# A change to a kernel

A Trainium2 kernel in Tile. Each change is traced through the code before it is run; then its result is given, and at the end why.

## The inputs

From the reference program:

~~~python
kernel_name = 'mk_conv_seq_d1_conv_nchw384_a830e4'
def setup_inputs(seed: int = 0):
    np.random.seed(seed)
    _w = jnp.asarray
    def _rec_inputs():
        import jax
        import jax.numpy as jnp
        _gk = jax.random.key(seed)
        x = -0.0005058 + 1 * jax.random.normal(jax.random.fold_in(_gk, 1), (4, 384, 48, 48), jnp.float32)
        return x
    x = _rec_inputs()
    def _L0_conv_setup():
        import jax, jax.numpy as jnp
        import numpy as np
        from jax import lax
        DIM = 384
        NUM_HEADS = 8
        HEAD_DIM = DIM // NUM_HEADS
        KS = 7
        LN_EPS = 1e-06
        BN_EPS = 1e-05
        def _layernorm(t, g, b):
            mu = jnp.mean(t, axis=-1, keepdims=True)
            var = jnp.mean(jnp.square(t - mu), axis=-1, keepdims=True)
            return (t - mu) * lax.rsqrt(var + LN_EPS) * g + b
        key = jax.random.key(seed)
        ks = jax.random.split(key, 8)
        B, C, H, W = (4, DIM, 48, 48)
        x = jax.random.normal(ks[0], (B, C, H, W), dtype=jnp.float32)
        conv_w = jax.random.normal(ks[1], (C, 1, KS, KS), dtype=jnp.float32) * (1.0 / KS)
        bn_gamma = jnp.ones((C,), jnp.float32)
        bn_beta = jnp.zeros((C,), jnp.float32)
        bn_mean = jnp.zeros((C,), jnp.float32)
        bn_var = jnp.ones((C,), jnp.float32)
        ln_gamma = jnp.ones((C,), jnp.float32)
        ln_beta = jnp.zeros((C,), jnp.float32)
        qkv_w = jax.random.normal(ks[2], (3 * C, C), dtype=jnp.float32) * C ** (-0.5)
        qkv_b = jnp.zeros((3 * C,), jnp.float32)
        proj_w = jax.random.normal(ks[3], (C, C), dtype=jnp.float32) * C ** (-0.5)
        proj_b = jnp.zeros((C,), jnp.float32)
        return dict(x=x, conv_w=conv_w, bn_gamma=bn_gamma, bn_beta=bn_beta, bn_mean=bn_mean, bn_var=bn_var, ln_gamma=ln_gamma, ln_beta=ln_beta, qkv_w=qkv_w, qkv_b=qkv_b, proj_w=proj_w, proj_b=proj_b)
    _L0_conv_all = _L0_conv_setup()
    _L0_conv_in = {k: v for k, v in _L0_conv_all.items() if k in ('conv_w', 'bn_gamma', 'bn_beta', 'bn_mean', 'bn_var', 'ln_gamma', 'ln_beta', 'qkv_w', 'qkv_b', 'proj_w', 'proj_b', )}
    del _L0_conv_all
    return {
        "x": x,
        "L0_conv_conv_w": _L0_conv_in["conv_w"],
        "L0_conv_bn_gamma": _L0_conv_in["bn_gamma"],
        "L0_conv_bn_beta": _L0_conv_in["bn_beta"],
        "L0_conv_bn_mean": _L0_conv_in["bn_mean"],
        "L0_conv_bn_var": _L0_conv_in["bn_var"],
        "L0_conv_ln_gamma": _L0_conv_in["ln_gamma"],
        "L0_conv_ln_beta": _L0_conv_in["ln_beta"],
        "L0_conv_qkv_w": _L0_conv_in["qkv_w"],
        "L0_conv_qkv_b": _L0_conv_in["qkv_b"],
        "L0_conv_proj_w": _L0_conv_in["proj_w"],
        "L0_conv_proj_b": _L0_conv_in["proj_b"],
    }
~~~

## The kernel

This version passes the check below. Parts that the changes do not touch are left out, as marked.

~~~python
from collections import deque
from contextlib import ExitStack
from itertools import chain, cycle
import concourse.bass as bass
import concourse.tile as tile
from concourse import mybir
from concourse.masks import make_identity
from concourse._compat import with_exitstack
F32 = mybir.dt.float32
AF = mybir.ActivationFunctionType
ALU = mybir.AluOpType
AX = mybir.AxisListType
P = 128
NH = 8
HD = 48
KS = 7
LN_EPS = 1e-6
BN_EPS = 1e-5
SAFE = 1e15
RG = 8
BATCH = 6
NSLOT = 12
X_SLOTS = 4, 7
OUT_SLOTS = 5, 8, 10
PE_TAPS = 10
def segments(a: bass.AP):
    heads = a[0:288].rearrange("(c h d) f -> h d c f", c=3, h=2)
    tails = a[288:384].rearrange("(h c r) f -> h r c f", h=2, c=3)
    return [(0, heads[0]), (48, tails[0]), (64, heads[1]), (112, tails[1])]
# ... lines 30 to 46 left out
):
    nc = tc.nc
    B, C, N = x.shape
    W = 48
    H = N // W
    CC = C // P
    G = RG * W
    NG = N // G
    NB = G // P
    NP = NH // 2
    KB = N // P
    SCALE = float(HD) ** -0.5
    HA = HD + 1
    NT = B * NG
    PAD = KS // 2
    const = ctx.enter_context(tc.tile_pool(name="const", bufs=1))
    big = ctx.enter_context(tc.tile_pool(name="big", bufs=1))
    work = ctx.enter_context(tc.tile_pool(name="work", bufs=2))
    dram = ctx.enter_context(tc.tile_pool(name="dram", bufs=2, space=bass.MemoryType.DRAM))
    ps_r = ctx.enter_context(tc.tile_pool(name="ps_r", bufs=3, space=bass.MemoryType.PSUM))
    ps_o = ctx.enter_context(tc.tile_pool(name="ps_o", bufs=1, space=bass.MemoryType.PSUM))
    ps_m = ctx.enter_context(tc.tile_pool(name="ps_m", bufs=1, space=bass.MemoryType.PSUM))
    engines = {mybir.EngineType.PE, mybir.EngineType.DVE, mybir.EngineType.Activation}
    ctx.enter_context(tc.manual_schedule(engines=engines))
    def ring():
        return ps_r.tile([P, 2, 512], F32, tag="r", name="r")
    def bank():
        return ps_m.tile([P, 512], F32, tag="m", name="m")
    def over_chunks(a):
        return a.rearrange("p (o g) -> p o g", o=1).to_broadcast([P, CC, G])
    def load_packed(dst, src, queue=nc.sync, tails=None):
        for p0, piece in segments(src):
            by = tails if tails and p0 % 64 else queue
            by.dma_start(out=dst[p0 : p0 + piece.shape[0]], in_=piece)
    xn = {}
    def load_x(b, g, queue=nc.sync):
        t = big.tile([P, CC, G], F32, tag=f"xn{g}", name=f"xn{b}_{g}")
        load_packed(t, x[b, :, g * G : (g + 1) * G], queue)
        xn[b, g] = t
    slabs = {}
    def load_slab(b, g, tails=None):
        first, end = max(0, g * RG - PAD), min(H, (g + 1) * RG + PAD)
        t = work.tile([P, CC, (RG + 2 * PAD) * W], F32, tag="slab", name=f"slab{b}_{g}")
        load_packed(t[:, :, 0 : (end - first) * W], x[b, :, first * W : end * W], tails=tails)
        slabs[b, g] = (t, first, end)
    loads = ExitStack()
    loads.enter_context(tc.manual_schedule(engines={mybir.EngineType.SP}))
    nc.scalar.preload_act_table_set("natural_log_exp_and_others")
    T0 = KS * KS
    natural = const.tile([P, CC, T0 + 3], F32, tag="natural", name="natural")
    norms = const.tile([P, 6, CC], F32, tag="norms", name="norms")
    vec = const.tile([P, CC, T0 + 3], F32, tag="vec", name="vec")
    cw, shift, gain, beta = vec[:, :, 0:T0], vec[:, :, T0], vec[:, :, T0 + 1], vec[:, :, T0 + 2]
    inv = const.tile([P, CC], F32, tag="inv", name="inv")
    neg_half = const.tile([P, CC], F32, tag="neg_half", name="neg_half")
    qk_vec = const.tile([P, 2, CC], F32, tag="qk_vec", name="qk_vec")
    vbp = const.tile([P, CC, 1], F32, tag="vbp", name="vbp")
    pb = const.tile([P, CC], F32, tag="pb", name="pb")
    ident = const.tile([P, P], F32, tag="ident", name="ident")
    mean_w = const.tile([P, P], F32, tag="mean_w", name="mean_w")
    eps = const.tile([P, 1], F32, tag="eps", name="eps")
    nc.gpsimd.memset(neg_half, -0.5)
    nc.sync.dma_start(out=norms[:, 0:4], in_=bn)
    nc.sync.dma_start(out=norms[:, 4:6], in_=ln)
    taps_in = big.tile([P, CC, T0], F32, tag="kt0", name="taps_in")
    nc.sync.dma_start(out=taps_in, in_=conv_w)
    load_slab(0, 0)
    load_x(0, 0, nc.scalar)
    nc.gpsimd.tensor_scalar_add(inv, norms[:, 3], BN_EPS)
    nc.gpsimd.tensor_tensor(inv, inv, neg_half, ALU.pow)
    make_identity(nc, ident)
    nc.gpsimd.memset(mean_w, 1.0 / C)
    nc.gpsimd.memset(eps, LN_EPS)
    nc.vector.tensor_copy(natural[:, :, T0 + 1 :], norms[:, 4:6].rearrange("p v c -> p c v"))
    nc.vector.tensor_mul(inv, inv, norms[:, 0])
    nc.vector.tensor_mul(natural[:, :, T0], norms[:, 2], inv)
    nc.vector.tensor_sub(natural[:, :, T0], norms[:, 1], natural[:, :, T0])
    for c in range(CC):
        nc.vector.tensor_scalar(
            natural[:, c, 0:T0], taps_in[:, c], inv[:, c : c + 1], None, ALU.mult
        )
    queues = cycle((nc.scalar, nc.gpsimd))
    for c in range(CC):
        for r, n, first in ((0, HD, 0), (64, HD, 1), (48, 16, 6), (112, 16, 7)):
            head = first + 2 * c if first < 6 else first
            ch = head * HD + (16 * c if first >= 6 else 0)
            while n:
                part = min(n, P - ch % P)
                next(queues).dma_start(
                    out=vec[r : r + part, c, :],
                    in_=natural[ch % P : ch % P + part, ch // P, :],
                )
                r, n, ch = r + part, n - part, ch + part
    w_qk = const.tile([P, CC, 2, CC, P], F32, tag="w_qk", name="w_qk")
    w_v = const.tile([P, CC, C], F32, tag="w_v", name="w_v")
    w_o = const.tile([P, CC, C], F32, tag="w_o", name="w_o")
    diagonals = [
        work.tile([P, 2, C], F32, tag="pt", name="pt", bufs=9) for _ in range(PE_TAPS * CC // 6)
    ]
    staged = [
        big.tile([P, CC, C], F32, tag=f"k{NG - 1 - i}", name=f"staged{i}") for i in range(2)
    ]
    load_packed(w_v, qkv_wT[:, 2 * C :])
    load_packed(staged[1], qkv_wT[:, C : 2 * C])
    load_x(0, 1)
    load_packed(staged[0], qkv_wT[:, 0:C])
    for g in range(2, NG):
        load_x(0, g)
    with nc.allow_non_contiguous_dma(reason="a few vectors, once"):
# ... lines 156 to 166 left out
    taps = sorted(range(KS * KS), key=lambda t: (abs(t // KS - PAD), abs(t % KS - PAD)))
    accs = {}
    def window(slab, a, g, first, end, c, tap):
        dy, dx = tap // KS - PAD, tap % KS - PAD
        r0, r1 = max(g * RG, -dy), min((g + 1) * RG, H - dy)
        c0, c1 = max(0, -dx), min(W, W - dx)
        if r0 >= r1:
            return None
        img = slab[:, c, : (end - first) * W].rearrange("p (h w) -> p h w", w=W)
        a = a.rearrange("p (h w) -> p h w", w=W)
        return (
            img[:, r0 + dy - first : r1 + dy - first, c0 + dx : c1 + dx],
            a[:, r0 - g * RG : r1 - g * RG, c0:c1],
        )
    def conv_ops(t):
        b, g = divmod(t, NG)
        if t + 1 < NT:
            load_slab(*divmod(t + 1, NG))
        slab, first, end = slabs[b, g]
        acc = work.tile([P, CC, G], F32, tag="acc", name=f"acc{t}")
        accs[t] = acc
        if t == 0:
            nc.vector.memset(acc, 0.0)
        for tap in taps if t else taps[PE_TAPS:]:
            for c in range(CC):
                part = window(slab, acc[:, c, :], g, first, end, c, tap)
                if not part:
                    continue
                src, dst = part
                weight = cw[:, c, tap : tap + 1]
                if tap == taps[0]:
                    nc.vector.tensor_scalar(
                        dst, src, weight, shift[:, c : c + 1], ALU.mult, ALU.add
                    )
                else:
                    nc.vector.scalar_tensor_tensor(dst, src, weight, dst, ALU.mult, ALU.add)
                yield
    def diagonal(c, i):
        n = c * PE_TAPS + i
        return diagonals[n // 6].rearrange("p i f -> p (i f)")[:, n % 6 * P : n % 6 * P + P]
    def make_diagonals():
        for c in range(CC):
            for i, tap in enumerate(taps[:PE_TAPS]):
                nc.scalar.mul(diagonal(c, i), ident, cw[:, c, tap : tap + 1])
    def first_products(dst, c):
        slab, first, end = slabs[0, 0]
        for i, tap in enumerate(taps[:PE_TAPS]):
            src, part = window(slab, dst, 0, first, end, c, tap)
            nc.tensor.matmul(
                part, lhsT=diagonal(c, i), rhs=src, start=i == 0, stop=i == PE_TAPS - 1
            )
    def spare(t, s, half):
        b, g = divmod(t, NG)
        other = 0.0
        if b + 1 < B and g:
            other += {(3, 1): 2.0, (4, 1): 2.1, (5, 1): 2.0, (8, 0): 2.5}.get((s, half), 0.0)
        if t:
            other += {(2, 0): 0.7, (4, 1): 1.4}.get((s, half), 0.0)
            other += 0.6 if half and s in OUT_SLOTS else 0.0
        if t + 1 < NT:
            first, second = norm_slots(t)
            other += {
                (first - 1, 1): 2.0,
                (first, 1): 2.1,
                (first + 1, 1): 2.0,
                (second + 1, 0): 4.4,
            }.get((s, half), 0.0)
        return max(0.0, 4.0 - other)
    def norm_slots(t):
        return (6, 9) if t else (7, 10)
    points, room = [], []
    for t in range(NT):
        if t % NG == 0 and t:
            points += [("kv", t, g, h) for g in range(NG) for h in range(2)]
            room += [4.0, 2.0, 4.0, 2.0, 4.0, 2.0, 4.0, 4.0, 2.0, 4.0, 4.0, 4.0]
# ... lines 242 to 255 left out
    def convolve(*point):
        for t in share[point]:
            if t not in streams:
                streams[t] = conv_ops(t)
            next(streams[t], None)
    def chunk_sum(src):
        s = work.tile([P, G], F32, tag="sum", name="sum")
        nc.vector.tensor_add(s, src[:, 0, :], src[:, 1, :])
        nc.vector.tensor_add(s, s, src[:, 2, :])
        return s
    def spread_mean(s):
        m = bank()
        nc.tensor.matmul(m[:, :G], lhsT=mean_w, rhs=s, start=True, stop=True)
        return m
    def centre(src, m):
        nc.vector.tensor_sub(src, src, over_chunks(m[:, :G]))
    def squares(src):
        sq = work.tile([P, CC, G], F32, tag="sq", name="sq", bufs=1)
        nc.scalar.activation(sq, src, AF.Square)
        return sq
    def inverse_root(m):
        y = work.tile([P, G], F32, tag="y", name="y", bufs=1)
        u = work.tile([P, G], F32, tag="u", name="u", bufs=1)
        nc.scalar.activation(u, m[:, :G], AF.Ln, bias=eps)
        nc.scalar.activation(y, u, AF.Exp, scale=-0.5)
        nc.scalar.activation(u, y, AF.Square)
        return m, y, u
    few = G // 32
    def sum_out(src):
        s = chunk_sum(src)
        blocks = work.tile([P, G], F32, tag="u", name="blocks", bufs=1)
        part = work.tile([P, few], F32, tag="part", name="part")
        parts = dram.tile([32, 4, few], F32, tag="parts", name="parts")
        four = work.tile([P, 4 * few], F32, tag="four", name="four")
        nc.vector.transpose(blocks, s)
        nc.vector.tensor_reduce(
            part, blocks.rearrange("p (k i) -> p k i", i=32), AX.X, ALU.add
        )
        nc.sync.dma_start(out=parts.rearrange("i q k -> q i k"), in_=part)
        nc.sync.dma_start(
            out=four,
            in_=parts.rearrange("i q k -> i (q k)")
            .rearrange("(o i) f -> o i f", o=1)
            .to_broadcast([4, 32, 4 * few]),
        )
        return four
    def sum_in(four):
        s = work.tile([P, few], F32, tag="few", name="few")
        nc.vector.tensor_reduce(
            s, four.rearrange("p (q k) -> p k q", k=few), AX.X, ALU.add
        )
        return s
    def spread(s):
        y = work.tile([P, G], F32, tag="y", name="y", bufs=1)
        nc.vector.transpose(
            y, s.rearrange("p (k i) -> p k i", i=1).to_broadcast([P, few, 32])
        )
        return y
    def centre_by(src, four):
        y = spread(sum_in(four))
        nc.vector.scalar_tensor_tensor(src, over_chunks(y), -1.0 / C, src, ALU.mult, ALU.add)
    def variance(four):
        s = sum_in(four)
        nc.vector.tensor_scalar(s, s, 1.0 / C, LN_EPS, ALU.mult, ALU.add)
        return s
    def few_root(v):
        y = work.tile([P, few], F32, tag="few_y", name="few_y")
        u = work.tile([P, few], F32, tag="few_u", name="few_u")
        nc.scalar.activation(u, v, AF.Ln)
        nc.scalar.activation(y, u, AF.Exp, scale=-0.5)
        nc.scalar.activation(u, y, AF.Square)
        return v, y, u
    def few_newton(v, y, u):
        nc.vector.tensor_mul(u, u, v)
        nc.vector.scalar_tensor_tensor(u, u, -1.0, y, ALU.add, ALU.mult)
        nc.vector.scalar_tensor_tensor(y, u, -0.5, y, ALU.mult, ALU.add)
        return spread(y)
    def newton(m, y, u):
        nc.vector.scalar_tensor_tensor(u, m[:, :G], eps, u, ALU.add, ALU.mult)
        nc.vector.scalar_tensor_tensor(u, u, -1.0, y, ALU.add, ALU.mult)
        nc.vector.scalar_tensor_tensor(y, u, -0.5, y, ALU.mult, ALU.add)
        return y
    def project(dst, weights, src, n=G):
        for c in range(CC):
            nc.tensor.matmul(dst, lhsT=weights(c), rhs=src(c), start=c == 0, stop=c == CC - 1)
    def gather_tails(dst, src):
        for c in range(CC):
            for r in (0, 64):
                nc.sync.dma_start(
                    out=dst[r + 16 * c : r + 16 * c + 16], in_=src[r + HD : r + 64, c, :]
                )
    keys, values = {}, {}
    def keys_values(b, g):
        src = xn[b, g]
        k = big.tile([P, CC, G], F32, tag=f"k{g}", name=f"k{b}_{g}")
        k3 = big.tile([P, G], F32, tag=f"kt{g}", name=f"kt{b}_{g}")
        v = big.tile([P, NB, NH, HA], F32, tag=f"v{g}", name=f"v{b}_{g}")
        keys[b, g], values[b, g] = (k, k3), v
        nc.gpsimd.memset(v[:, :, :, HD:HA], 1.0)
        for u0 in range(-NB, CC, 2):
            r = ring()
            for j in range(2):
                u = u0 + j
                if u >= 0:
                    project(r[:, j, :G], lambda c: w_qk[:, c, 1, u, :], lambda c: src[:, c, :])
                else:
                    blk = u + NB
                    project(
                        r[:, j, :C],
                        lambda c: src[:, c, blk * P : (blk + 1) * P],
                        lambda c: w_v[:, c, :],
                    )
            for j in range(2):
                u = u0 + j
                if u >= 0:
                    nc.scalar.activation(
                        k[:, u, :], r[:, j, :G], AF.Identity, bias=qkb[:, 1, u : u + 1]
                    )
                else:
                    nc.scalar.copy(
                        v[:, u + NB, :, 0:HD], r[:, j, :C].rearrange("p (h d) -> p h d", d=HD)
                    )
            if u == CC - 1:
                gather_tails(k3, k)
            yield
    qkb = const.tile([P, 2, CC], F32, tag="qkb", name="qkb")
    bias = dram.tile([C, CC], F32, tag="bias", name="bias", bufs=1)
    rows = [None] * CC
    def shift_rows(some):
        r = ring() if len(some) > 1 else None
        for j, i in enumerate(some):
            rows[i] = bank()[0:1, :C] if r is None else r[0:1, j, :C]
            project(
                rows[i],
                lambda c: beta[:, c : c + 1],
                lambda c: staged[i][:, c, :] if i < 2 else w_v[:, c, :],
            )
    def copy_rows(some, row):
        for i in some:
            nc.scalar.copy(row[0:1, :, i], rows[i])
    def scale_values():
        for c in range(CC):
            nc.scalar.mul(w_v[:, c], w_v[:, c], gain[:, c : c + 1])
    def scale_rows(i, c):
        heads = staged[i][:, c, 0:288].rearrange("p (u h d) -> p u h d", h=2, d=HD)
        tails = staged[i][:, c, 288:384].rearrange("p (h u r) -> p h u r", h=2, r=16)
        for h in range(2):
            w = w_qk[:, c, i, :, 64 * h : 64 * h + 64]
            nc.scalar.mul(w[:, :, 0:HD], heads[:, :, h, :], gain[:, c : c + 1])
            nc.scalar.mul(w[:, :, HD:64], tails[:, h, :, :], gain[:, c : c + 1])
    def bias_columns():
        columns = const.tile([P, CC, 3], F32, tag="columns", name="columns")
        with nc.allow_non_contiguous_dma(reason="a few vectors, once"):
            load_packed(columns, bias)
        for i in range(2):
            nc.vector.tensor_add(qkb[:, i, :], qk_vec[:, i, :], columns[:, :, i])
        nc.vector.tensor_add(qkb[:, 0, :], qkb[:, 0, :], beta)
        nc.vector.tensor_add(vbp, vbp, columns[:, :, 2:3])
    def output_bias():
        m = bank()
        for co in range(CC):
            project(
                m[:, co : co + 1],
                lambda c: w_o[:, c, co * P : (co + 1) * P],
                lambda c: vbp[:, c, :],
            )
        nc.vector.tensor_add(pb, pb, m[:, 0:CC])
    queries = {}
    def query_step(t, u, m=None):
        b, g = divmod(t, NG)
        if u == 0:
            q = work.tile([P, CC, G], F32, tag="q", name=f"q{t}")
            q3 = work.tile([P, G], F32, tag="qt", name=f"qt{t}")
            queries[t] = q, q3
        q = queries[t][0]
        m = bank() if m is None else m
        project(m[:, :G], lambda c: w_qk[:, c, 0, u, :], lambda c: xn[b, g][:, c, :])
        nc.scalar.activation(q[:, u, :], m[:, :G], AF.Identity, bias=qkb[:, 0, u : u + 1])
    def query_end(t, rs):
        acc = accs.pop(t)
        q, q3 = queries[t]
        nc.vector.tensor_mul(acc, acc, over_chunks(rs))
        for c in range(CC):
            nc.vector.scalar_tensor_tensor(
                q[:, c, :], acc[:, c, :], gain[:, c : c + 1], q[:, c, :], ALU.mult, ALU.add
            )
        gather_tails(q3, q)
    sums = ps_o.tile([P, 512], F32, tag="o", name="o")
    outputs = {}
    ended = []
    def pair_end():
        if not ended:
            return
        t, p = ended.pop()
        if p == 0:
            ao = work.tile([P, CC, G], F32, tag="ao", name=f"ao{t}")
            ao3 = work.tile([P, G], F32, tag="aot", name=f"aot{t}", bufs=1)
            den = dram.tile([NH, G], F32, tag="den", name=f"den{t}")
            outputs[t] = ao, ao3, den
        ao, ao3, den = outputs[t]
        dst = ao[:, p, :] if p < CC else ao3
        final = t == NT - 1
        if final and p == 0:
            nc.gpsimd.memset(ao, 0.0)
            nc.gpsimd.memset(ao3, 0.0)
        for j in range(2):
            r = 64 * j
            if final and j:
                nc.vector.tensor_copy(dst[r : r + HA], sums[r : r + HA, :G])
            else:
                nc.scalar.copy(dst[r : r + HA], sums[r : r + HA, :G])
            nc.sync.dma_start(out=den[2 * p + j : 2 * p + j + 1], in_=dst[r + HD : r + HA])
        if p == NP - 1 and not final:
            for c in range(CC):
                for r in (0, 64):
                    nc.sync.dma_start(
                        out=ao[r + HD : r + 64, c, :], in_=ao3[r + 16 * c : r + 16 * c + 16]
                    )
    def reciprocals(t, h0, h1):
        few = NH * G // P
        n = (h1 - h0) * G // few
        rd = work.tile([P, few], F32, tag="rd", name="rd")[0:n]
        nc.sync.dma_start(
            out=rd, in_=outputs[t][2][h0:h1].rearrange("h (k f) -> (h k) f", f=few)
        )
        nc.vector.reciprocal(rd, rd)
        for bound, op in ((SAFE, ALU.is_le), (1 / SAFE, ALU.is_ge)):
            nc.vector.scalar_tensor_tensor(inside[0:n], rd, bound, inside[0:n], op, ALU.mult)
        return rd
    def divide(t, n=NH):
        rb = work.tile([P, CC, G], F32, tag="rb", name="rb", bufs=1)
        rden = dram.tile([NH, G], F32, tag="rden", name=f"rden{t}")
# ... lines 488 to 504 left out
    def load_residual(t):
        b, g = divmod(t, NG)
        xr = work.tile([P, CC, G], F32, tag="xr", name=f"xr{t}", bufs=1)
        nc.sync.dma_start(
            out=xr, in_=x[b, :, g * G : (g + 1) * G].rearrange("(c p) n -> p c n", p=P)
        )
        residuals[t] = xr
    def output_step(t, co):
        ao = outputs[t][0]
        m = bank()
        project(m[:, :G], lambda c: w_o[:, c, co * P : (co + 1) * P], lambda c: ao[:, c, :])
        finish(t, co, m[:, :G])
    def finish(t, co, m):
        b, g = divmod(t, NG)
        xr = residuals[t]
        nc.vector.scalar_tensor_tensor(
            xr[:, co, :], m, pb[:, co : co + 1], xr[:, co, :], ALU.add, ALU.add
        )
        nc.sync.dma_start(
            out=out[b, co * P : (co + 1) * P, g * G : (g + 1) * G], in_=xr[:, co, :]
        )
    weighing = []
    def scores(t, s):
# ... lines 528 to 531 left out
        for kb in range(k0, k0 + BATCH):
# ... lines 533 to 541 left out
            pt = work.tile([P, 2, G], F32, tag="pt", name="pt", bufs=9)
# ... lines 543 to 547 left out
    def weigh():
        t, p, batch = weighing.pop(0)
        for kb, pt in batch:
            for j in range(2):
                r = 64 * j
                nc.tensor.matmul(
                    sums[r : r + HA, :G],
                    lhsT=values[t // NG, kb // NB][:, kb % NB, 2 * p + j, :],
                    rhs=pt[:, j, :],
                    start=kb == 0,
                    stop=kb == KB - 1,
                )
        if batch[-1][0] == KB - 1:
            ended.append((t, p))
    streams[1] = conv_ops(1)
    early = chain(conv_ops(0), streams[1])
    def convolve_first(n):
        for _ in range(n):
            next(early, None)
    r = ring()
    products = r[:, 0, :G], r[:, 1, :G], sums[:, :G]
    def add_products(c):
        a = accs[0][:, c, :]
        nc.vector.scalar_tensor_tensor(a, products[c], shift[:, c : c + 1], a, ALU.add, ALU.add)
    make_diagonals()
    first_products(products[0], 0)
    convolve_first(14)
    src = xn[0, 0]
    m = spread_mean(chunk_sum(src))
    convolve_first(3)
    centre(src, m)
    row = work.tile([P, C, CC], F32, tag="rb", name="row", bufs=1)
    shift_rows((2,))
    first_products(products[1], 1)
    sq = squares(src)
    copy_rows((2,), row)
    scale_values()
    convolve_first(4)
    m = spread_mean(chunk_sum(sq))
    root = inverse_root(m)
    shift_rows((1, 0))
    copy_rows((1, 0), row)
    nc.sync.dma_start(out=bias.rearrange("(o c) i -> o c i", o=1), in_=row[0:1])
    convolve_first(4)
    nc.vector.tensor_mul(src, src, over_chunks(newton(*root)))
    for c in range(CC):
        scale_rows(1, c)
    add_products(0)
    add_products(1)
    convolve_first(2)
    s = chunk_sum(xn[0, 1])
    for g in range(NG):
        making = keys_values(0, g)
        src = xn[0, g + 1] if g + 1 < NG else accs[0]
        m = spread_mean(s)
        centre(src, m)
        sq = squares(src)
        next(making)
        convolve_first(3)
        m = spread_mean(chunk_sum(sq))
        root = inverse_root(m)
        if g == 0:
            bias_columns()
        next(making)
        if g == NG - 1:
            r, r2 = ring(), ring()
            for u, m in enumerate((r[:, 0], r[:, 1], r2[:, 0])):
                query_step(0, u, m)
        convolve_first(7)
        rs = newton(*root)
        if g + 1 < NG:
            nc.vector.tensor_mul(src, src, over_chunks(rs))
        else:
            query_end(0, rs)
        next(making)
        if g == 0:
            first_products(products[2], 2)
        if g < CC:
            scale_rows(0, g)
        convolve_first(6)
        if g == 1:
            add_products(2)
        if g + 2 <= NG:
            s = chunk_sum(xn[0, g + 2] if g + 2 < NG else accs[0])
    for t in range(NT):
        b, g = divmod(t, NG)
        if g == 0 and b:
            weigh()
            pair_end()
            src = xn[b, NG - 1]
            for gk in range(NG):
                making = keys_values(b, gk)
                next(making)
                if gk == 4:
                    rs = few_newton(*root)
                    nc.vector.tensor_mul(src, src, over_chunks(rs))
                convolve("kv", t, gk, 0)
                next(making)
                if gk == 3:
                    root = few_root(variance(four))
                convolve("kv", t, gk, 1)
                if gk == 0:
                    four = sum_out(src)
                if gk == 1:
                    centre_by(src, four)
                if gk == 2:
                    four = sum_out(sq)
                next(making)
                if gk == 1:
                    sq = squares(src)
        following = t + 1 < NT
        coming = None
        sent = {}
        first, second = norm_slots(t)
        for s in range(NSLOT):
            scores(t, s)
            if s == 2 and t:
                rb = divide(t - 1)
            if s == 0 and not following:
                ending = big.tile([P, CC, G], F32, tag="xn0", name="ending")
                nc.gpsimd.memset(ending[:, 0, :], 0.0)
                for j in range(2):
                    r = 64 * j
                    nc.sync.dma_start(
                        out=ending[r : r + HD, 0, :], in_=proj_wT[(6 + j) * HD : (7 + j) * HD]
                    )
                    nc.gpsimd.tensor_copy(
                        ending[:, 1, r : r + 64], ident[:, r + HD : r + HA].to_broadcast([P, 64])
                    )
            if s == NSLOT - 1 and not following:
                load_residual(t)
                rb = divide(t, 6)
            if s == X_SLOTS[1] + 1 and coming is not None:
                rs = few_newton(*root)
                nc.vector.tensor_mul(coming, coming, over_chunks(rs))
            if s == second + 1 and following:
                query_end(t + 1, few_newton(*root))
            if s == X_SLOTS[0] + 1 and coming is not None:
                sq = squares(coming)
            if s == first + 1 and following:
                sq = squares(accs[t + 1])
            if (s == X_SLOTS[1] and coming is not None) or (s == second and following):
                v = variance(sent.pop("x" if s == X_SLOTS[1] else "local"))
            convolve("slot", t, s, 0)
            if s == 0:
                if t:
                    load_residual(t - 1)
                if b + 1 < B:
                    load_x(b + 1, g)
                    coming = xn[b + 1, g - 1] if g else None
            if s < CC and following:
                query_step(t + 1, s)
            if t == 0 and s == CC:
                output_bias()
            if s in OUT_SLOTS and t:
                output_step(t - 1, OUT_SLOTS.index(s))
            if weighing[0][0] != t or s:
                weigh()
            if (s == X_SLOTS[1] and coming is not None) or (s == second and following):
                root = few_root(v)
            convolve("slot", t, s, 1)
            if s == X_SLOTS[0] and coming is not None:
                centre_by(coming, sent.pop("x"))
            if s == first and following:
                centre_by(accs[t + 1], sent.pop("local"))
            if s == OUT_SLOTS[0] - 1 and t:
                ao = outputs[t - 1][0]
                nc.vector.tensor_mul(ao, ao, rb)
            if s == NSLOT - 1 and not following:
                ao = outputs[t][0]
                nc.vector.tensor_mul(ao, ao, rb)
            if s == X_SLOTS[0] - 1 and coming is not None:
                sent["x"] = sum_out(coming)
            if s == first - 1 and following:
                sent["local"] = sum_out(accs[t + 1])
            if s == X_SLOTS[0] + 1 and coming is not None:
                sent["x"] = sum_out(sq)
            if s == first + 1 and following:
                sent["local"] = sum_out(sq)
    weigh()
    pair_end()
    ao, ao3, _ = outputs[NT - 1]
    r, r2 = ring(), ring()
    parts = r[:, 0, :G], r[:, 1, :G], r2[:, 0, :G]
    def first_six(co):
        for c in range(CC):
            nc.tensor.matmul(
                parts[co],
                lhsT=w_o[:, c, co * P : (co + 1) * P],
                rhs=ao[:, c, :],
                start=c == 0,
                stop=False,
            )
    def last_two(co):
        nc.tensor.matmul(
            parts[co],
            lhsT=ending[:, 0, co * P : (co + 1) * P],
            rhs=ao3,
            start=False,
            stop=True,
        )
# ... lines 749 to 764 left out
def conv_attention(tc: tile.TileContext, *args):
    nc = tc.nc
    few = NH * RG * 48 // P
    with tc.tile_pool(name="keep", bufs=1) as keep:
        inside = keep.tile([P, few], F32, tag="inside", name="inside")
        outside = keep.tile([P, few], F32, tag="outside", name="outside")
        ones = keep.tile([P, 1], F32, tag="ones_col", name="ones_col")
        total = keep.tile([1, 1], F32, tag="total", name="total")
        flag = keep.tile([1, 1], mybir.dt.int32, tag="flag", name="flag")
# ... lines 774 to 776 left out
        def count(m):
            nc.vector.tensor_scalar(outside, inside, 0.5, None, ALU.is_lt)
            counts.append(m[0:1, :few])
            nc.tensor.matmul(counts[0], lhsT=ones, rhs=outside, start=True, stop=True)
        def decide():
            nc.vector.tensor_reduce(total, counts[0], AX.X, ALU.add)
            nc.vector.tensor_copy(flag, total)
# ... lines 784 to 802 left out
):
    nc = tc.nc
    B, C, N = x.shape
    W = 48
    H = N // W
    CC = C // P
    G = RG * W
    NG = N // G
    NB = G // P
    NP = NH // 2
    KB = N // P
    SCALE = float(HD) ** -0.5
    HA = HD + 1
    KP = 64 + HA
    const = ctx.enter_context(tc.tile_pool(name="const", bufs=1))
    work = ctx.enter_context(tc.tile_pool(name="work", bufs=2))
    kv = ctx.enter_context(tc.tile_pool(name="kv", bufs=NG + 1))
    ps_s = ctx.enter_context(tc.tile_pool(name="ps_s", bufs=2, space=bass.MemoryType.PSUM))
    ps_o = ctx.enter_context(tc.tile_pool(name="ps_o", bufs=1, space=bass.MemoryType.PSUM))
    ps_m = ctx.enter_context(tc.tile_pool(name="ps_m", bufs=3, space=bass.MemoryType.PSUM))
    def psum():
        return ps_m.tile([P, 512], F32, tag="m", name="pm")
    x_tiles = {}
    def load_x(b):
        t = const.tile([P, CC, N], F32, tag="x", name=f"x{b}")
        for c in range(CC):
            nc.sync.dma_start(out=t[:, c, :], in_=x[b, c * P : (c + 1) * P, :])
        x_tiles[b] = t
    load_x(0)
    ident = const.tile([P, P], F32, tag="ident", name="ident")
    make_identity(nc, ident)
    neg_half = const.tile([P, NB], F32, tag="neg_half", name="neg_half")
    nc.gpsimd.memset(neg_half, -0.5)
    def load(name, src, shape):
        t = const.tile(shape, F32, tag=name, name=name)
        nc.scalar.dma_start(out=t, in_=src)
        return t
    cw = load("cw", conv_w, [P, CC, KS * KS])
# ... lines 841 to 844 left out
    ln_p = const.tile([P, 2, NP], F32, tag="ln_p", name="ln_p")
    qkb = const.tile([P, 2, NP], F32, tag="qkb", name="qkb")
    nc.gpsimd.memset(ln_p, 0.0)
    nc.gpsimd.memset(qkb, 0.0)
    ones = const.tile([1, NP], F32, tag="ones", name="ones")
# ... lines 850 to 856 left out
    w_qk = const.tile([P, CC, 2, NH, 64], F32, tag="w_qk", name="w_qk")
    w_v = const.tile([P, CC, C], F32, tag="w_v", name="w_v")
    w_o = const.tile([P, CC, C], F32, tag="w_o", name="w_o")
    nc.gpsimd.memset(w_qk, 0.0)
    for c in range(CC):
        rows = qkv_wT[c * P : (c + 1) * P, :]
# ... lines 863 to 869 left out
    inv = const.tile([P, CC], F32, tag="inv", name="inv")
    shift = const.tile([P, CC], F32, tag="shift", name="shift")
# ... lines 872 to 878 left out
    def normalized(src, dst):
        xt = work.tile([P, NB, C], F32, tag="xt", name="xt")
        st = work.tile([P, NB, nc.vector.BN_STATS_DIM], F32, tag="st", name="st")
        mv = work.tile([P, NB, nc.vector.BN_AGGR_DIM], F32, tag="mv", name="mv")
        rs = work.tile([P, NB], F32, tag="rs", name="rs")
# ... lines 884 to 907 left out
    def x_normalized(b, g):
        xs = x_tiles[b]
        kept = {}
        def dst(xt, blk):
            kept["xn"] = xt
            return xt[:, blk, :].rearrange("p (h d) -> p h d", d=HD)
# ... lines 914 to 916 left out
        xnT = work.tile([P, CC, G], F32, tag="xnT", name="xnT")
# ... lines 918 to 931 left out
        return xnT
    def pair_projection(xnT, which, p, dst):
        ps = psum()
        for c in range(CC):
            nc.tensor.matmul(
                ps[:, :G],
                lhsT=w_qk[:, c, which, 2 * p : 2 * p + 2, :].rearrange("p h d -> p (h d)"),
                rhs=xnT[:, c, :],
                start=c == 0,
                stop=c == CC - 1,
            )
        nc.scalar.activation(dst, ps[:, :G], AF.Identity, bias=qkb[:, which, p : p + 1])
    keys, values = {}, {}
    def kv_part(b, g):
        xnT = yield from x_normalized(b, g)
        k = kv.tile([P, NP, G], F32, tag="k", name=f"k{b}_{g}")
        v = kv.tile([P, NB, NH, HA], F32, tag="v", name=f"v{b}_{g}")
# ... lines 949 to 969 left out
    taps = sorted(range(KS * KS), key=lambda t: t != KS * KS // 2)
    queries, residuals = {}, {}
    def q_part(b, g):
        xs = x_tiles[b]
        xr = work.tile([P, CC, G], F32, tag="xr", name=f"xr{b}_{g}")
        nc.gpsimd.tensor_copy(xr, xs[:, :, g * G : (g + 1) * G])
        residuals[b, g] = xr
        acc = work.tile([P, CC, G], F32, tag="acc", name="acc", bufs=1)
# ... lines 978 to 997 left out
        lt = work.tile([P, NB, NH, 64], F32, tag="lt", name="lt", bufs=1)
# ... lines 999 to 1005 left out
        for p in range(NP):
            q = work.tile([P, G], F32, tag="q", name=f"q{b}_{g}_{p}", bufs=2 * NP)
# ... lines 1008 to 1022 left out
    def max_part(b, g, p):
        q = queries[b, g][p]
        part = work.tile([P, 2 * NB, NG], F32, tag="part", name="part")
# ... lines 1026 to 1040 left out
        neg = work.tile([P, 2 * NB], F32, tag="neg", name="neg")
        nc.vector.tensor_reduce(neg, part, AX.X, ALU.max, negate=True)
        tp = psum()
        nc.tensor.transpose(tp[: 2 * NB, :P], neg, ident)
        negT = work.tile([2 * NB, P], F32, tag="negT", name="negT")
# ... lines 1046 to 1054 left out
    def pair_output(b, g, p, osb):
        if p == 0:
            outputs[b, g] = work.tile([P, NB, NH, HD], F32, tag="ao", name="ao", bufs=1)
# ... lines 1058 to 1066 left out
        rden = work.tile([P, NB, 2, 1], F32, tag="rden", name="rden")
# ... lines 1068 to 1074 left out
    def group_output(b, g):
        ao = outputs.pop((b, g))
        xr = residuals.pop((b, g))
        aoT = work.tile([P, CC, G], F32, tag="aoT", name="aoT", bufs=1)
# ... lines 1079 to 1106 left out
    def advance(n):
        for _ in range(n):
            while behind:
                try:
                    next(behind[0])
                    break
                except StopIteration:
                    behind.popleft()
            else:
                return
    def finish():
        while behind:
            advance(1)
    def attention(b, g, p, ahead, units):
        q = queries[b, g][p]
        o = ps_o.tile([P, 512], F32, tag="o", name="o")
        osb = work.tile([P, G], F32, tag="osb", name="osb")
        nc.gpsimd.memset(osb[32:64, :], 0.0)
        def weigh(kb, pt):
            for j in range(2):
                r = 64 * j
                nc.tensor.matmul(
                    o[r : r + HA, :G],
                    lhsT=values[b, kb // NB][:, kb % NB, 2 * p + j, :],
                    rhs=pt[:, j, :],
                    start=kb == 0,
                    stop=kb == KB - 1,
                )
        last = None
        for kb in range(KB):
            s = ps_s.tile([P, 2, 512], F32, tag="s", name="s")
# ... lines 1138 to 1147 left out
            pt = work.tile([P, 2, G], F32, tag="pt", name="pt", bufs=3)
# ... lines 1149 to 1169 left out
        for _ in max_part(b, 0, 0):
# ... lines 1171 to 1193 left out
def kernel(**inputs):
# ... lines 1195 to 1198 left out
    B, C, H, W = x.shape
    def given(name):
        return np.asarray(inputs["L0_conv_" + name])
    def by_channel(*names):
        return np.stack([given(n) for n in names]).reshape(len(names), -1, P).transpose(2, 0, 1)
    def by_pair(v):
        return v.reshape(-1, NH // 2, 2, HD).transpose(2, 3, 0, 1)
    qkv_b = given("qkv_b")
    ln = np.stack([given("ln_gamma"), given("ln_beta")])
# ... lines 1208 to 1221 left out
    for name, a in laid.items():
        a = np.ascontiguousarray(a)
        arrays[f"in_{name}_dram"] = a
        args.append(
            nc.dram_tensor(
# ... lines 1227 to 1229 left out
    args.append(nc.dram_tensor("out_0_dram", (B, C, H * W), F32, kind="ExternalOutput").ap())
# ... lines 1231 to 1235 left out
~~~

## The check

Each version is built for the chip and then run in the instruction-level simulator with its race detector on. The run must end, and the outputs must be finite and agree with the reference within bounds. A version can fail by a data race, a semaphore race, a deadlock, NaN or inf, wrong values, a read of memory that it has not written, or a refusal by the build. The simulator fills memory that was never written with NaN and refuses most reads of bytes that still belong to an earlier tile. Tile gives a tile its slot at its first write; tiles of one tag take their slots in the order in which the code first writes them, while other ready work may be reordered; a deadlock over slots is found when the kernel is built.

## Change 1, to the kernel above

~~~diff
--- before.py
+++ after.py
@@ -79,9 +79,9 @@
             by = tails if tails and p0 % 64 else queue
             by.dma_start(out=dst[p0 : p0 + piece.shape[0]], in_=piece)
     xn = {}
-    def load_x(b, g, queue=nc.sync):
+    def load_x(b, g):
         t = big.tile([P, CC, G], F32, tag=f"xn{g}", name=f"xn{b}_{g}")
-        load_packed(t, x[b, :, g * G : (g + 1) * G], queue)
+        load_packed(t, x[b, :, g * G : (g + 1) * G])
         xn[b, g] = t
     slabs = {}
     def load_slab(b, g, tails=None):
@@ -90,7 +90,9 @@
         load_packed(t[:, :, 0 : (end - first) * W], x[b, :, first * W : end * W], tails=tails)
         slabs[b, g] = (t, first, end)
     loads = ExitStack()
-    loads.enter_context(tc.manual_schedule(engines={mybir.EngineType.SP}))
+    loads.enter_context(
+        tc.manual_schedule(engines={mybir.EngineType.SP, mybir.EngineType.Pool})
+    )
     nc.scalar.preload_act_table_set("natural_log_exp_and_others")
     T0 = KS * KS
     natural = const.tile([P, CC, T0 + 3], F32, tag="natural", name="natural")
@@ -106,17 +108,17 @@
     mean_w = const.tile([P, P], F32, tag="mean_w", name="mean_w")
     eps = const.tile([P, 1], F32, tag="eps", name="eps")
     nc.gpsimd.memset(neg_half, -0.5)
-    nc.sync.dma_start(out=norms[:, 0:4], in_=bn)
-    nc.sync.dma_start(out=norms[:, 4:6], in_=ln)
-    taps_in = big.tile([P, CC, T0], F32, tag="kt0", name="taps_in")
-    nc.sync.dma_start(out=taps_in, in_=conv_w)
-    load_slab(0, 0)
-    load_x(0, 0, nc.scalar)
-    nc.gpsimd.tensor_scalar_add(inv, norms[:, 3], BN_EPS)
-    nc.gpsimd.tensor_tensor(inv, inv, neg_half, ALU.pow)
     make_identity(nc, ident)
     nc.gpsimd.memset(mean_w, 1.0 / C)
     nc.gpsimd.memset(eps, LN_EPS)
+    nc.sync.dma_start(out=norms[:, 0:4], in_=bn)
+    nc.scalar.dma_start(out=norms[:, 4:6], in_=ln)
+    taps_in = big.tile([P, CC, T0], F32, tag="kt0", name="taps_in")
+    nc.scalar.dma_start(out=taps_in, in_=conv_w)
+    load_slab(0, 0)
+    load_x(0, 0)
+    nc.gpsimd.tensor_scalar_add(inv, norms[:, 3], BN_EPS)
+    nc.gpsimd.tensor_tensor(inv, inv, neg_half, ALU.pow)
     nc.vector.tensor_copy(natural[:, :, T0 + 1 :], norms[:, 4:6].rearrange("p v c -> p c v"))
     nc.vector.tensor_mul(inv, inv, norms[:, 0])
     nc.vector.tensor_mul(natural[:, :, T0], norms[:, 2], inv)
@@ -125,7 +127,7 @@
         nc.vector.tensor_scalar(
             natural[:, c, 0:T0], taps_in[:, c], inv[:, c : c + 1], None, ALU.mult
         )
-    queues = cycle((nc.scalar, nc.gpsimd))
+    queues = cycle((nc.gpsimd, nc.scalar, nc.gpsimd))
     for c in range(CC):
         for r, n, first in ((0, HD, 0), (64, HD, 1), (48, 16, 6), (112, 16, 7)):
             head = first + 2 * c if first < 6 else first
@@ -204,14 +206,15 @@
     def diagonal(c, i):
         n = c * PE_TAPS + i
         return diagonals[n // 6].rearrange("p i f -> p (i f)")[:, n % 6 * P : n % 6 * P + P]
-    def make_diagonals():
-        for c in range(CC):
-            for i, tap in enumerate(taps[:PE_TAPS]):
-                nc.scalar.mul(diagonal(c, i), ident, cw[:, c, tap : tap + 1])
-    def first_products(dst, c):
+    def make_diagonals(c, first=0, end=PE_TAPS):
+        for i in range(first, end):
+            nc.scalar.mul(diagonal(c, i), ident, cw[:, c, taps[i] : taps[i] + 1])
+    coming_products = deque((c, i) for c in range(CC) for i in range(PE_TAPS))
+    def first_products(n):
         slab, first, end = slabs[0, 0]
-        for i, tap in enumerate(taps[:PE_TAPS]):
-            src, part = window(slab, dst, 0, first, end, c, tap)
+        for _ in range(n):
+            c, i = coming_products.popleft()
+            src, part = window(slab, sums[:, :G], 0, first, end, c, taps[i])
             nc.tensor.matmul(
                 part, lhsT=diagonal(c, i), rhs=src, start=i == 0, stop=i == PE_TAPS - 1
             )
@@ -233,7 +236,7 @@
             }.get((s, half), 0.0)
         return max(0.0, 4.0 - other)
     def norm_slots(t):
-        return (6, 9) if t else (7, 10)
+        return (6, 9) if t else (8, 10)
     points, room = [], []
     for t in range(NT):
         if t % NG == 0 and t:
@@ -266,6 +269,10 @@
     def spread_mean(s):
         m = bank()
         nc.tensor.matmul(m[:, :G], lhsT=mean_w, rhs=s, start=True, stop=True)
+        return m
+    def spread_sum(src):
+        m = bank()
+        project(m[:, :G], lambda c: mean_w, lambda c: src[:, c, :])
         return m
     def centre(src, m):
         nc.vector.tensor_sub(src, src, over_chunks(m[:, :G]))
@@ -379,7 +386,6 @@
                 gather_tails(k3, k)
             yield
     qkb = const.tile([P, 2, CC], F32, tag="qkb", name="qkb")
-    bias = dram.tile([C, CC], F32, tag="bias", name="bias", bufs=1)
     rows = [None] * CC
     def shift_rows(some):
         r = ring() if len(some) > 1 else None
@@ -390,9 +396,20 @@
                 lambda c: beta[:, c : c + 1],
                 lambda c: staged[i][:, c, :] if i < 2 else w_v[:, c, :],
             )
-    def copy_rows(some, row):
-        for i in some:
-            nc.scalar.copy(row[0:1, :, i], rows[i])
+    def rows_out(some):
+        row = work.tile([P, C, CC], F32, tag="rb", name="row", bufs=1)
+        row = row.rearrange("p c n -> p (c n)")[0:1, 0 : C * len(some)]
+        row = row.rearrange("o (c n) -> o c n", n=len(some))
+        for j, i in enumerate(some):
+            nc.scalar.copy(row[:, :, j], rows[i])
+        bias = dram.tile([C, len(some)], F32, tag=f"bias{some[0]}", name="bias", bufs=1)
+        columns = const.tile(
+            [P, CC, len(some)], F32, tag=f"columns{some[0]}", name=f"columns{some[0]}"
+        )
+        nc.sync.dma_start(out=bias.rearrange("(o c) i -> o c i", o=1), in_=row)
+        with nc.allow_non_contiguous_dma(reason="a few vectors, once"):
+            load_packed(columns, bias)
+        return columns
     def scale_values():
         for c in range(CC):
             nc.scalar.mul(w_v[:, c], w_v[:, c], gain[:, c : c + 1])
@@ -403,14 +420,12 @@
             w = w_qk[:, c, i, :, 64 * h : 64 * h + 64]
             nc.scalar.mul(w[:, :, 0:HD], heads[:, :, h, :], gain[:, c : c + 1])
             nc.scalar.mul(w[:, :, HD:64], tails[:, h, :, :], gain[:, c : c + 1])
-    def bias_columns():
-        columns = const.tile([P, CC, 3], F32, tag="columns", name="columns")
-        with nc.allow_non_contiguous_dma(reason="a few vectors, once"):
-            load_packed(columns, bias)
-        for i in range(2):
-            nc.vector.tensor_add(qkb[:, i, :], qk_vec[:, i, :], columns[:, :, i])
+    def key_bias(columns):
+        nc.vector.tensor_add(qkb[:, 1, :], qk_vec[:, 1, :], columns[:, :, 0])
+        nc.vector.tensor_add(vbp, vbp, columns[:, :, 1:2])
+    def query_bias(columns):
+        nc.vector.tensor_add(qkb[:, 0, :], qk_vec[:, 0, :], columns[:, :, 0])
         nc.vector.tensor_add(qkb[:, 0, :], qkb[:, 0, :], beta)
-        nc.vector.tensor_add(vbp, vbp, columns[:, :, 2:3])
     def output_bias():
         m = bank()
         for co in range(CC):
@@ -564,71 +579,76 @@
     def convolve_first(n):
         for _ in range(n):
             next(early, None)
-    r = ring()
-    products = r[:, 0, :G], r[:, 1, :G], sums[:, :G]
     def add_products(c):
         a = accs[0][:, c, :]
-        nc.vector.scalar_tensor_tensor(a, products[c], shift[:, c : c + 1], a, ALU.add, ALU.add)
-    make_diagonals()
-    first_products(products[0], 0)
-    convolve_first(14)
+        nc.vector.scalar_tensor_tensor(
+            a, sums[:, :G], shift[:, c : c + 1], a, ALU.add, ALU.add
+        )
+    make_diagonals(0)
+    first_products(3)
+    convolve_first(2)
     src = xn[0, 0]
-    m = spread_mean(chunk_sum(src))
-    convolve_first(3)
+    m = spread_sum(src)
+    first_products(4)
+    convolve_first(4)
     centre(src, m)
-    row = work.tile([P, C, CC], F32, tag="rb", name="row", bufs=1)
-    shift_rows((2,))
-    first_products(products[1], 1)
     sq = squares(src)
-    copy_rows((2,), row)
+    make_diagonals(1, 0, PE_TAPS // 2)
+    convolve_first(4)
+    m = spread_sum(sq)
+    root = inverse_root(m)
+    shift_rows((2, 1))
+    first_products(3)
     scale_values()
-    convolve_first(4)
-    m = spread_mean(chunk_sum(sq))
-    root = inverse_root(m)
-    shift_rows((1, 0))
-    copy_rows((1, 0), row)
-    nc.sync.dma_start(out=bias.rearrange("(o c) i -> o c i", o=1), in_=row[0:1])
+    columns = rows_out((1, 2))
     convolve_first(4)
     nc.vector.tensor_mul(src, src, over_chunks(newton(*root)))
+    make_diagonals(1, PE_TAPS // 2)
     for c in range(CC):
         scale_rows(1, c)
-    add_products(0)
-    add_products(1)
-    convolve_first(2)
-    s = chunk_sum(xn[0, 1])
     for g in range(NG):
+        last = g == NG - 1
+        src = accs[0] if last else xn[0, g + 1]
         making = keys_values(0, g)
-        src = xn[0, g + 1] if g + 1 < NG else accs[0]
+        next(making)
+        convolve_first(8 if last else 4)
+        if g % 2 == 0:
+            add_products(g // 2)
+        if g == 3:
+            query_bias(columns)
+        s = chunk_sum(src)
+        if g == 0:
+            key_bias(columns)
+        if last:
+            next(making)
         m = spread_mean(s)
+        convolve_first(4)
         centre(src, m)
         sq = squares(src)
-        next(making)
+        if not last:
+            next(making)
         convolve_first(3)
         m = spread_mean(chunk_sum(sq))
         root = inverse_root(m)
-        if g == 0:
-            bias_columns()
         next(making)
-        if g == NG - 1:
+        if g == 1:
+            shift_rows((0,))
+            columns = rows_out((0,))
+            make_diagonals(2)
+        if 0 < g <= CC:
+            scale_rows(0, g - 1)
+        if last:
             r, r2 = ring(), ring()
             for u, m in enumerate((r[:, 0], r[:, 1], r2[:, 0])):
                 query_step(0, u, m)
-        convolve_first(7)
+        else:
+            first_products(5 if g < 4 else 0)
+        convolve_first(8)
         rs = newton(*root)
-        if g + 1 < NG:
+        if last:
+            query_end(0, rs)
+        else:
             nc.vector.tensor_mul(src, src, over_chunks(rs))
-        else:
-            query_end(0, rs)
-        next(making)
-        if g == 0:
-            first_products(products[2], 2)
-        if g < CC:
-            scale_rows(0, g)
-        convolve_first(6)
-        if g == 1:
-            add_products(2)
-        if g + 2 <= NG:
-            s = chunk_sum(xn[0, g + 2] if g + 2 < NG else accs[0])
     for t in range(NT):
         b, g = divmod(t, NG)
         if g == 0 and b:
@@ -681,12 +701,12 @@
                 rs = few_newton(*root)
                 nc.vector.tensor_mul(coming, coming, over_chunks(rs))
             if s == second + 1 and following:
-                query_end(t + 1, few_newton(*root))
+                query_end(t + 1, few_newton(*root) if t else newton(*root))
             if s == X_SLOTS[0] + 1 and coming is not None:
                 sq = squares(coming)
             if s == first + 1 and following:
                 sq = squares(accs[t + 1])
-            if (s == X_SLOTS[1] and coming is not None) or (s == second and following):
+            if (s == X_SLOTS[1] and coming is not None) or (s == second and following and t):
                 v = variance(sent.pop("x" if s == X_SLOTS[1] else "local"))
             convolve("slot", t, s, 0)
             if s == 0:
@@ -699,16 +719,20 @@
                 query_step(t + 1, s)
             if t == 0 and s == CC:
                 output_bias()
+            if t == 0 and s in (first, second):
+                m = spread_mean(sent.pop("local"))
             if s in OUT_SLOTS and t:
                 output_step(t - 1, OUT_SLOTS.index(s))
             if weighing[0][0] != t or s:
                 weigh()
             if (s == X_SLOTS[1] and coming is not None) or (s == second and following):
-                root = few_root(v)
+                root = few_root(v) if t else inverse_root(m)
+            if s == first and t == 0:
+                centre(accs[1], m)
             convolve("slot", t, s, 1)
             if s == X_SLOTS[0] and coming is not None:
                 centre_by(coming, sent.pop("x"))
-            if s == first and following:
+            if s == first and following and t:
                 centre_by(accs[t + 1], sent.pop("local"))
             if s == OUT_SLOTS[0] - 1 and t:
                 ao = outputs[t - 1][0]
@@ -719,11 +743,11 @@
             if s == X_SLOTS[0] - 1 and coming is not None:
                 sent["x"] = sum_out(coming)
             if s == first - 1 and following:
-                sent["local"] = sum_out(accs[t + 1])
+                sent["local"] = (sum_out if t else chunk_sum)(accs[t + 1])
             if s == X_SLOTS[0] + 1 and coming is not None:
                 sent["x"] = sum_out(sq)
             if s == first + 1 and following:
-                sent["local"] = sum_out(sq)
+                sent["local"] = (sum_out if t else chunk_sum)(sq)
     weigh()
     pair_end()
     ao, ao3, _ = outputs[NT - 1]
~~~

### Trace

1. Hunks in order.
 - `load_x` loses `queue`; all x loads go on SP.
 - `loads` also puts Pool in code order.
 - The first memsets move up; `norms[:, 4:6]` and `taps_in` load on the scalar queue; `queues` cycles over three entries.
 - `make_diagonals(c, first, end)`; `first_products(n)` pops from `coming_products` into `sums` only.
 - `norm_slots(0)` becomes (8, 10).
 - New `spread_sum`: three matmuls into bank `m`.
 - `rows_out` replaces `copy_rows`: tag `rb`, DRAM tags `bias1`/`bias0`, const tags `columns1`/`columns0`.
 - `key_bias` and `query_bias` replace `bias_columns`.
 - The prologue and g loop are rewritten.
 - At t = 0 the local norm uses `chunk_sum`/`spread_mean`/`inverse_root`/`newton`.

2. Startup order. Can Pool in code order form a cycle? Pool runs the memsets and `make_identity`, then `tensor_scalar_add(inv, norms[:, 3], ...)`, which waits for an SP load that waits for nothing, then pow, then its `vec` DMAs, which wait for `natural` from DVE. DVE needs `inv` (Pool), `norms[:, 4:6]` and `taps_in` (two DMAs issued on ACT before any `vec` DMA there). Every edge points backward in code order. `neg_half` is written before pow reads it.

3. Products in `sums`. 30 entries are popped: 3 + 4 + 3 = 10 before the loop (c = 0), then 5 at each of g = 0..3. `add_products(g // 2)` runs at g = 0, 2, 4, giving c = 0, 1, 2.
 - g = 0: add c = 0, then products c = 1, i = 0..4.
 - g = 1: i = 5..9.
 - g = 2: add c = 1, then c = 2 starts with `start=i == 0`.
 - g = 3: c = 2 ends; g = 4 adds it.
 No group starts before the former one is read. Tap 0 is the centre, whose window is the full 8 by 48, so the whole [P, G] is set; the Trainium skill's PSUM page says a starting matmul clears the bits of its own 2 KiB bank, and the matmuls interleaved here go to `m` and `r` tiles, which are other banks.

4. Diagonals. n = 10c + i, six per tile. n 0..9 are made first, 10..14 after `squares`, 15..19 before the loop, 20..29 at g = 1. Products for c = 1 start at g = 0 and for c = 2 at g = 2, each after its writer. First writes go tile 0, 1, 2, 3, 4, in five of the nine `pt` slots, before any score tile.

5. Is the convolution of t = 0 complete when it is summed? 39 taps times 3 = 117 yields, since for g = 0 no window is empty. Prologue: 2 + 4 + 4 + 4 = 14. Each of g = 0..4: 4 + 4 + 3 + 8 = 19, so 109. At g = 5 `convolve_first(8 if last else 4)` gives 117, then `chunk_sum(src)`. It is exact, and add c = 2 came at g = 4.
 The former code had 27 + 80 = 107 at its `chunk_sum(accs[0])`, with 117 reached only before `query_end`. That left ten late edge-tap operations out of one group's mean and variance, evidently within the bounds; the new count takes them in.

6. Slabs. Stream 1's first step, after those 117, loads slab 2 into slab 0's slot. The last readers of slab 0 are the products of g = 3 and operation 117, both earlier. No wait points forward.

7. Row sums and biases. `shift_rows((2, 1))` takes a ring tile, row 2 in half 0 and row 1 in half 1, and reads `w_v` before `scale_values()`. `rows_out((1, 2))` puts `rows[1]` in column 0 and `rows[2]` in column 1; `key_bias` reads 0 for keys and `1:2` for `vbp`. Shapes: row [1, 384, 2] to bias [384, 2]; heads [48, 3, 2] into `columns[p0:...]`. With one row the last dimension is 1, as in `vbp`.
 Is `qkb[:, 1]` written before its first use? The first `next(making)` has u = -3, -2, values only; the second has u = 0 and comes after `key_bias`. `query_bias` runs at g = 3 with the `columns` rebound at g = 1, before `query_step(0, ...)` at g = 5. The column bytes are 24 + 12 against 36, and the `rb` tile has the old shape.

8. Single bank `m` at g = 1. `root = inverse_root(m)` keeps `m` until `newton`, yet `shift_rows((0,))` takes `bank()` before `newton` in the code. Does PE wait for ever? PE waits for the release, which follows the DVE read in `newton`. DVE before that has only `convolve_first(8)`, needing slab, `cw` and `acc`, and `newton` needs Ln, Exp and Square, which ACT has ahead of the `rows_out` copy. So DVE reaches `newton` with nothing from the stalled PE or ACT; `m` is freed, the row matmul runs, ACT copies, and g = 2 may take the bank. It is a stall, not a cycle.
 `staged[0]` (tag `k5`) is last read by `scale_rows(0, 2)` at g = 3, and `k5` is written at g = 5. `scale_rows(0, g - 1)` covers c = 0..2. `staged[1]` (tag `k4`) is done before the loop.

9. Other uses of `m`, `y`, `u`. Prologue: first `spread_sum` then `centre`; second then `newton`; between them only ring and `sums`. `mean_w` holds 1/C, so three accumulated matmuls give the mean. Loop: `spread_mean(s)` is read by `centre` before the next one. At g = 5 the query steps use ring tiles. `making` gets three calls at each g, the last included, so `gather_tails` always runs.

10. t = 0 in the main loop. `coming` is None (g = 0). Slot 7: `chunk_sum(accs[1])`. Slot 8: the pop and `spread_mean`, then `centre(accs[1], m)`. Slot 9: squares, then sum. Slot 10: pop, `inverse_root(m)`; the variance line is guarded by `and t`. Slot 11: `query_end(1, newton(*root))`, the last slot. Between slots 10 and 11 no printed line takes `bank()` or a `u`/`y` tile: `output_step` needs t, `query_step` stops at slot 2, `output_bias` is slot 3. For t > 0, (6, 9) and the few-lane path are as before.

11. Is `accs[1]` complete at slot 7? It has 147 steps; 4 + 3 + 8 = 15 are now done early, against 123 - 117 = 6 before, and the sum moves from slot 6 to 7. The lines that form `share` are left out, as is the body of `scores`; the printed changes only give this stream more steps and more time.

12. Weighing. No fault followed to an end. The riskiest access is the `m` bank taken by `shift_rows((0,))` while `newton` still has to read the old one; it closes because `rs = newton(*root)` on DVE depends only on earlier ACT work. A remaining doubt is the unseen `share`. The forecast is that the version passes.

Verdict before the run: it passes the check (chance of passing: 88 in 100).

### Result

The version passed the check. It also gave the right result on a Trainium2 chip.

## Why change 1 passed

A near version deadlocked:

~~~text
DeadlockException: Deadlock detected!
Tile v1_0_5820 (needed by I-5821, InstMemset from kernel.py::361) is waiting for a slot of tag 'v0' of pool 'big' (bufs=1); all of that tag's slots are held by v0_0_321.
Tile v1_1_5875 (needed by I-5876, InstMemset from kernel.py::361) is waiting for a slot of tag 'v1' of pool 'big' (bufs=1); all of that tag's slots are held by v0_1_406.
Tile v1_2_5926 (needed by I-5927, InstMemset from kernel.py::361) is waiting for a slot of tag 'v2' of pool 'big' (bufs=1); all of that tag's slots are held by v0_2_515.
[cut]
~~~

From that version to this one:

~~~diff
--- before.py
+++ after.py
@@ -215,5 +215,5 @@
         for _ in range(n):
             c, i = coming_products.popleft()
-            src, part = window(slab, products[c], 0, first, end, c, taps[i])
+            src, part = window(slab, sums[:, :G], 0, first, end, c, taps[i])
             nc.tensor.matmul(
                 part, lhsT=diagonal(c, i), rhs=src, start=i == 0, stop=i == PE_TAPS - 1
@@ -580,9 +580,9 @@
         for _ in range(n):
             next(early, None)
-    r = ring()
-    products = r[:, 0, :G], r[:, 1, :G], sums[:, :G]
     def add_products(c):
         a = accs[0][:, c, :]
-        nc.vector.scalar_tensor_tensor(a, products[c], shift[:, c : c + 1], a, ALU.add, ALU.add)
+        nc.vector.scalar_tensor_tensor(
+            a, sums[:, :G], shift[:, c : c + 1], a, ALU.add, ALU.add
+        )
     make_diagonals(0)
     first_products(3)
@@ -598,7 +598,6 @@
     m = spread_sum(sq)
     root = inverse_root(m)
-    shift_rows((2,))
-    shift_rows((1,))
-    first_products(5)
+    shift_rows((2, 1))
+    first_products(3)
     scale_values()
     columns = rows_out((1, 2))
@@ -614,11 +613,8 @@
         next(making)
         convolve_first(8 if last else 4)
-        if g == 0:
-            add_products(0)
+        if g % 2 == 0:
+            add_products(g // 2)
         if g == 3:
-            add_products(1)
             query_bias(columns)
-        if last:
-            add_products(2)
         s = chunk_sum(src)
         if g == 0:
@@ -647,5 +643,5 @@
                 query_step(0, u, m)
         else:
-            first_products(4 if g < 4 else len(coming_products))
+            first_products(5 if g < 4 else 0)
         convolve_first(8)
         rs = newton(*root)
~~~

The easiest place to break was the row sums in the prologue. `bank()` has one slot, and `rows_out((1, 2))` copies `rows[1]` before `rows[2]`. PE, DVE and ACT are all under `manual_schedule`, in code order.

The near version wrote `shift_rows((2,))` and then `shift_rows((1,))`. A single index takes `bank()`, so row 2 held `m` and row 1 needed the same slot. ACT's first copy waited for row 1's matmuls on PE. Those waited for `m`, and `m` was freed only by the copy of `rows[2]`, queued behind on ACT. That is a cycle on every schedule.

`shift_rows((2, 1))` closes it: `len(some) > 1` takes one `ring()` tile, both rows have their own half, and the copies may run in either order.

The message names `v0`, `v1` and `v2`, held by `v0_0`, `v0_1` and `v0_2`, and is cut. Those are likely consequences: with PE stopped, batch 0's values are never consumed, so batch 1's memsets find no slot. The deciding rule, one slot plus in-order engines, comes from the code; the message confirms only a slot deadlock.

In the kernel before, `copy_rows((2,), row)` stood before `shift_rows((1, 0))`, which used the ring. The near version was refused while being built, so no program of it reached a chip.

The trace in hindsight. The forecast was right. Step 9 decided it, with "between them only ring and sums", together with step 7's "row 2 in half 0 and row 1 in half 1". Neither named the copy order that makes two banks fatal; step 8 gave its care to the lone row at g = 1, whose own copy frees the bank. Recounted: 14 + 5 × 19 + 8 = 117, and 27 + 80 = 107 before. Step 11 rested on the left-out lines that form `share`; the pass settles that its doubt caused no failure in that run. No second fault was named.

To carry over. When results that shared a wide tile are split over a one-slot tag, compare the order in which the slots are taken with the order in which an in-order engine reads them; the reverse order is a deadlock.
